# A change to a kernel

A Trainium2 kernel in raw Bass. Each change is traced through the code before it is run; then its result is given, and at the end why.

## The inputs

The reference program's inputs, by name, type and shape:

~~~text
x: float32 [128, 64, 1024]
itok_B_3_7: int32 [128]
itok_B_4_50: int32 [128]
L0_cond_A: float32 [8, 1024, 16]
L0_cond_B: float32 [8, 16, 1024]
L0_attn_bv_q: float32 [4, 256]
L0_attn_bv_k: float32 [4, 256]
L0_attn_bv_v: float32 [4, 256]
L0_cond2_A: float32 [64, 1024, 16]
L0_cond2_B: float32 [64, 16, 1024]
L0_ffn_W_res: float32 [16, 1024]
L0_ffn_W_pre: float32 [4, 1024]
L0_ffn_W_post: float32 [4, 1024]
L0_ffn_H_res_base: float32 [4, 4]
L0_ffn_H_pre_base: float32 [4]
L0_ffn_H_post_base: float32 [4]
L0_ffn_gate: float32 [1]
L0_ffn_W_branch: float32 [256, 256]
~~~

## The kernel

This version passes the check below. Parts that the changes do not touch are left out, as marked.

~~~python
from contextlib import ExitStack
import concourse.bass as bass
from concourse import mybir
ALU = mybir.AluOpType
ACT = mybir.ActivationFunctionType
AX = mybir.AxisListType.X
F32 = mybir.dt.float32
I32 = mybir.dt.int32
U32 = mybir.dt.uint32
P = 128
B, T, D = 128, 64, 1024
H, HD, R = 4, 256, 16
NA1, NA2 = 8, 64
NPAIR = B // 2
NGRP = NPAIR // 4
NBODY = NGRP // 2
NCH = D // P
NLG = 24 + R
TAU = 0.1
EPS = 1.1920929e-07
SCALE = 4.0 * float(HD) ** -0.5
CP = 16
NCHAIN = 2
NBATCH = NPAIR // (CP * NCHAIN)
HALF = 50
PER_BODY = 24
BPB = NBODY // NBATCH
C_ID, C_SEL, C_MQ, C_MR, C_M8, C_M4, C_CAU, C_EYE = 0, 128, 192, 194, 196, 204, 208, 272
NCON = 288
def program(nc, io):
    with ExitStack() as ctx:
        def sb(name, shape, dt=F32):
            return ctx.enter_context(nc.sbuf_tensor(name, shape, dt))
        def sem(name, n=None):
            if n is None:
                return ctx.enter_context(nc.semaphore(name))
            return [ctx.enter_context(nc.semaphore(f"{name}{i}")) for i in range(n)]
        tab_m = nc.dram_tensor("tab_m", [NA1 * R, H * R], F32).ap()
        tab_c = nc.dram_tensor("tab_c", [NA1 * R * NA2, H * R], F32).ap()
        tab_lg = nc.dram_tensor("tab_lg", [NA2 * R, NLG], F32).ap()
        tab_av = nc.dram_tensor("tab_av", [NA1 * R, D], F32).ap()
        tab_t2 = nc.dram_tensor("tab_t2", [NA2, P, HD], F32).ap()
# ... lines 43 to 64 left out
        brow = sb("brow", [P, 2, 2, D])
        bt = sb("bt", [P, 2, 2, NCH, P])
        cbuf = sb("cbuf", [P, 8192])
        a2_tab = cbuf[:, :]
        ut = cbuf[:, 0:4096].rearrange("p (u j c) -> p u j c", u=2, j=4)
        t2 = cbuf[:, 4096:8192].rearrange("p (u k c) -> p u k c", u=2, k=8)
        av = sb("av", [P, 2, D])
        soft = sb("soft", [P, 2, 4, H * T])
        prob = sb("prob", [P, 2, 4, H * T])
        c_stage = soft[:, :, :, :].rearrange("p u j c -> p (u j c)")
        obd = sb("obd", [P, 2, H * P])
        ubuf = sb("ubuf", [P, 2, H * P])
        mbd = sb("mbd", [P, 2, H, P])
        cbd = sb("cbd", [P, 2, H, 4 * R])
        lbd = sb("lbd", [P, 2, 4 * NLG])
        bn1 = sb("bn1", [P, 2, P])
# ... lines 81 to 98 left out
        ps = ctx.enter_context(nc.psum_tensor("ps", [P, 8, 512], F32))
# ... lines 100 to 104 left out
        wbr = ubuf[:, 1, :]
        bvt = sb("bvt", [H, 3, HD])
        bst = sb("bst", [H, 3, HD])
        bal = sb("bal", [H, 4])
        vqc = sb("vqc", [P, 2, 2, H])
        mst = mbd[:, 0, :, :]
        c24 = mbd[0:24, :, :, :].rearrange("p u h c -> p (u h c)")
        ws = av[:, :, :].rearrange("p u (j c) -> p u j c", j=H)
        eps_c = sb("eps_c", [P, 1])
        idx_av = sb("idx_av", [P, 2], U32)
        mout = cbd[:, 0, 0, :]
        lgs = prob[:, 0, :, :].rearrange("p j c -> p (j c)")
        lgo = prob[:, 1, :, :].rearrange("p j c -> p (j c)")
        in_con = sem("in_con"); in_ids = sem("in_ids"); in_a1 = sem("in_a1"); in_b2 = sem("in_b2")
        in_a2 = sem("in_a2"); in_w = sem("in_w"); in_bv = sem("in_bv"); in_h = sem("in_h")
        bind = sem("bind"); bind_t = sem("bind_t"); bind_c = sem("bind_c")
        a1_scaled = sem("a1_scaled"); vrow = sem("vrow"); avt_made = sem("avt_made")
        tm_mm = sem("tm_mm"); tm_mask = sem("tm_mask"); tm_made = sem("tm_made")
        tc_mm = sem("tc_mm"); tc_ev = sem("tc_ev"); tc_out = sem("tc_out")
        tl_mm = sem("tl_mm"); tl_ev = sem("tl_ev"); tl_t = sem("tl_t"); tl_ev2 = sem("tl_ev2")
        tw_mm = sem("tw_mm"); tw_ev = sem("tw_ev")
        tw_out = sem("tw_out", 2)
        tab_out = sem("tab_out"); tg_out = sem("tg_out"); gate_ok = sem("gate_ok")
        gexp = sem("gexp"); link_ok = sem("link_ok"); ix_ok = sem("ix_ok", 2)
        idx_ok = sem("idx_ok"); nx_ok = sem("nx_ok", 2); t2_copy = sem("t2_copy"); zeros_ok = sem("zeros_ok")
        x_in = sem("x_in", 4); b_in = sem("b_in", 2); rows_in = sem("rows_in", 2)
        wt_mm = sem("wt_mm", 2); wt_ok = sem("wt_ok", 2); cp_ok = sem("cp_ok", 2)
        xb_mm = sem("xb_mm", 2); bn_ok = sem("bn_ok", 2);
# ... lines 133 to 146 left out
        f_mm = sem("f_mm", 4); f_ok = sem("f_ok", 4); out_ok = sem("out_ok", 4)
        def bc(ap, axis, shape):
            return ap.unsqueeze(axis).broadcast_to(shape)
        block = ctx.enter_context(nc.Block())
        @block.sync
        def _(sp):
            sp.dma_start(ids[:, :], io["ids2"].unsqueeze(0)).then_inc(in_ids, 16)
            sp.dma_start(bvt[:, :, :], io["bv"].rearrange("k h c -> h k c")).then_inc(in_bv, 16)
            sp.dma_start(con[:, :], io["con"]).then_inc(in_con, 16)
            sp.dma_start(rowno[:, :], io["rowno"]).then_inc(in_con, 16)
            sp.dma_start(id1r[:, :], io["id1r"]).then_inc(in_con, 16)
            sp.dma_start(id2r[:, :], io["id2r"]).then_inc(in_con, 16)
            sp.dma_start(a1c, io["a1c"]).then_inc(in_a1, 16)
            sp.dma_start(a1t, io["a1t"]).then_inc(in_a1, 16)
            sp.dma_start(b2_tab.rearrange("p (i c) -> p i c", i=NA2),
                         io["b2g"].rearrange("i p c -> p i c")).then_inc(in_b2, 16)
            sp.dma_start(wct, io["wct"]).then_inc(in_w, 16)
            sp.dma_start(wbr.rearrange("p (k c) -> p k c", k=2),
                         io["w_branch"].rearrange("(k p) c -> p k c", p=P)).then_inc(in_w, 16)
            sp.dma_start(a2_tab, io["a2c"]).then_inc(in_a2, 16)
            for k, w in enumerate(("h_res", "h_pre", "h_post")):
                n0, n1 = (0, 16, 20, 24)[k:k + 2]
                sp.dma_start(base24[:, n0:n1], bass.AP(io[w].tensor, 0, [[0, P], [1, n1 - n0]])
                             ).then_inc(in_h, 16)
            sp.dma_start(gate[:, 0:1], bass.AP(io["gate"].tensor, 0, [[0, P], [1, 1]])
                         ).then_inc(in_h, 16)
            sp.dma_start(tab_t2[:, 0:H * R, :], io["a2t"]).then_inc(t2_copy, 16)
            sp.wait_ge(avt_made, 2)
            sp.dma_start(tab_av, a1t).then_inc(tab_out, 16)
            sp.wait_ge(tm_made, 1)
            sp.dma_start(tab_m, mout).then_inc(tab_out, 16)
            for k in range(2):
                sp.wait_ge(tc_ev, 8 * (k + 1))
                sp.dma_start(tab_c.rearrange("(p i) c -> p i c", p=P)[:, 32 * k:32 * k + 32, :],
                             c_stage.rearrange("p (i c) -> p i c", c=H * R)).then_inc(tc_out, 16)
                sp.wait_ge(tc_out, 16 * (k + 1))
            sp.wait_ge(tl_ev2, 8)
            sp.dma_start(tab_lg.rearrange("(k p) c -> p k c", p=P)[:, :, 0:24],
                         lgo[:, 0:8 * 24].rearrange("p (k c) -> p k c", c=24)).then_inc(tg_out, 16)
            sp.wait_ge(tl_ev, 3)
            gram = tab_lg.rearrange("(i k s r) c -> k s r i c", k=4, s=2, r=R)
            for k in range(4):
                for s in range(2):
                    p0 = (2 * k + s) * R
                    sp.dma_start(gram[k, s, :, :, 24:NLG],
                                 lgs[p0:p0 + R, 0:256].rearrange("p (i s c) -> p s i c", s=2, c=R)
                                 [:, s]).then_inc(tg_out, 16)
            sp.wait_ge(tc_mm, 16)
            def load_a(body, first=False):
                for u in range(2):
                    if not first:
                        sp.wait_ge(xb_mm[u], 2 * body)
                    for k in range(2):
                        sp.dma_start(xt[:, u, 2 * k:2 * k + 2, :],
                                     io["x"][bass.ds(((body * 2 + u) * 2 + k) * 2, 2)]
                                     .rearrange("n p c -> p n c")).then_inc(x_in[2 * u + k], 16)
            load_a(0, first=True)
# ... lines 204 to 206 left out
            def adapters(u, body):
                return [sp.value_load(ids[0:1, bass.ds((body * 2 + u) * 8 + q, 1)], min_val=0,
                                      max_val=NA2 - 1) for q in range(8)]
            def load_t2(u, i2):
                for q in range(8):
                    sp.dma_start(t2[:, u, q, :],
                                 tab_t2[bass.ds(i2[q], 1)].rearrange("i k c -> (i k) c")
                                 ).then_inc(t2_in[u], 16)
            def load_x(u, body, first=False):
                for k in range(2):
                    if not first:
                        sp.wait_ge(out_ok[2 * u + k], 16 * body)
                    sp.dma_start(xt[:, u, 2 * k:2 * k + 2, :],
                                 io["xrow"][bass.ds(((body * 2 + u) * 2 + k) * 2, 2)]
                                 .rearrange("n p c -> p n c")).then_inc(x_in[2 * u + k], 16)
            def store_c(u, body):
                for k in range(2):
                    for j in (2 * k, 2 * k + 1):
                        sp.wait_ge(f_ok[j], 4 * body + 2 * u + 2)
                    sp.dma_start(io["out"][bass.ds(((body * 2 + u) * 2 + k) * 2, 2)]
                                 .rearrange("n p c -> p n c"),
                                 xt[:, u, 2 * k:2 * k + 2, :]).then_inc(out_ok[2 * u + k], 16)
            for u in range(2):
                sp.wait_ge(xb_mm[u], 2 * NBODY)
                sp.wait_ge(tw_out[u], 16 * 16)
            sp.wait_ge(t2_copy, 16)
            sp.wait_ge(tw_mm, 32)
            for u in range(2):
                load_t2(u, adapters(u, 0))
                load_x(u, 0, first=True)
            with sp.Fori(0, NBODY - 1) as body:
# ... lines 238 to 247 left out
        def _(pe):
            pe.wait_ge(in_con, 64)
            pe.wait_ge(bind, 1)
            for w in range(2):
                for k in range(2):
                    mm = pe.transpose(ps[:, 0, (2 * w + k) * H:(2 * w + k + 1) * H],
                                      bst[:, w, k * P:(k + 1) * P], ident[0:H, 0:H])
            mm.then_inc(bind_t, 1)
            for h in range(H):
                mm = pe.matmul(ps[:, 1 + h // 2, (h % 2) * HD:(h % 2 + 1) * HD],
                               ident[0:H, h:h + 1].broadcast_to([H, P]), bst[:, 1, :],
                               start=True, stop=True)
            mm.then_inc(vrow, 1)
            pe.wait_ge(a1_scaled, 2)
            for h in range(H):
                for k in range(2):
                    c = (2 * h + k) * P
                    mm = pe.matmul(ps[:, 3, h * P:(h + 1) * P], a1qk[:, c:c + P], a1c[:, c:c + P],
                                   start=(k == 0), stop=(k == 1))
            mm.then_inc(tm_mm, 1)
            pe.wait_ge(in_b2, 16)
            b2v = b2_tab.rearrange("p (i k r) -> p i k r", i=NA2, k=NCH)
            n = 0
            for half in range(2):
                for h in range(H):
                    for s in range(2):
                        if n >= 4:
                            pe.wait_ge(tc_ev, n - 3)
                        for k in range(2):
                            c = 2 * h + k
                            mm = pe.matmul(ps[:, 4 + n % 4, 0:HD], a1v[:, c * P:(c + 1) * P],
                                           b2v[:, 32 * half + 16 * s:32 * half + 16 * s + 16, c, :],
                                           start=(k == 0), stop=(k == 1))
                        mm.then_inc(tc_mm, 1)
                        n += 1
            pe.wait_ge(in_w, 32)
# ... lines 284 to 286 left out
            for s in range(2):
                for c in range(NCH):
                    mm = pe.matmul(ps[0:24, s, :], wct[:, c * 24:(c + 1) * 24],
                                   a2_tab[:, c * D + s * 512:c * D + (s + 1) * 512],
                                   start=(c == 0), stop=(c == NCH - 1))
                mm.then_inc(tl_mm, 1)
            for i in range(8):
                for c in range(NCH):
                    for k in range(4):
                        a = a2_tab[:, c * D + (4 * i + k) * 2 * R:c * D + (4 * i + k + 1) * 2 * R]
                        mm = pe.matmul(ps[32 * k:32 * k + 32, 2, i * 2 * R:(i + 1) * 2 * R], a, a,
                                       start=(c == 0), stop=(c == NCH - 1))
            mm.then_inc(tl_mm, 1)
            pe.wait_ge(tl_ev, 2)
            for k in range(8):
                mm = pe.matmul(ps[:, 0, k * 24:(k + 1) * 24],
                               c24[:, k * P:(k + 1) * P], ident[0:24, 0:24],
                               start=True, stop=True)
            mm.then_inc(tl_t, 1)
            pe.wait_ge(tc_ev, 16)
            for g in range(8):
                for j in range(H):
# ... lines 309 to 311 left out
                    for k in range(2):
                        c = 2 * j + k
                        mm = pe.matmul(ps[:, 4 + j, 0:HD],
                                       a2_tab[:, c * D + g * P:c * D + (g + 1) * P],
                                       wbr[:, k * HD:(k + 1) * HD], start=(k == 0), stop=(k == 1))
                    mm.then_inc(tw_mm, 1)
            def turn_b(u, body, first=False):
                pe.wait_ge(b_in[u], 32 * (body + 1))
                for w in range(2):
                    for k in range(2):
                        if not (first and u == 0 and w == 0):
                            pe.wait_ge(wt_ok[k], 4 * body + 2 * u + w)
                        for c in range(4):
                            mm = pe.transpose(ps[:, k, c * P:(c + 1) * P],
                                              brow[:, u, w, (4 * k + c) * P:(4 * k + c + 1) * P],
                                              ident)
                        mm.then_inc(wt_mm[k], 1)
            def xb(u, w, body, first=False):
                if w == 0:
# ... lines 331 to 336 left out
                for c in range(NCH):
                    for j in range(4):
                        mm = pe.matmul(ps[32 * j:32 * j + 32, 2 + u, w * P:(w + 1) * P],
                                       bt[:, u, w, c, 32 * j:32 * j + 32],
                                       xt[:, u, j, c * P:(c + 1) * P],
                                       start=(c == 0), stop=(c == NCH - 1))
                mm.then_inc(xb_mm[u], 1)
            def turn(u, body):
                pe.wait_ge(bn_ok[u], 2 * body + 2)
                pe.transpose(ps[:, 2 + u, 256:384], btc[:, u, 0:P], ident)
            def query(u, body):
                pe.wait_ge(cp_ok[u], body + 1)
                pe.wait_ge(bd_ok[u], 3 * body + 1)
                for h in range(H):
                    mm = pe.matmul(ps[:, 2 + u, h * T:(h + 1) * T], mbd[:, u, h, :],
                                   btc[:, u, P:P + T], start=True, stop=True)
                mm.then_inc(q_mm[u], 1)
            def score(u, body, first=False):
                pe.wait_ge(q_ok[u], body + 1)
                if not (first and u == 0):
                    pe.wait_ge(s_min[1 - u], 2 * body + 2 * u)
                for j in range(4):
                    pe.matmul(ps[:, 4 + j, 0:H * T], btc[32 * j:32 * j + 32, u, 0:P],
                              qt[32 * j:32 * j + 32, u, :], start=True,
                              stop=True).then_inc(s_mm[u], 1)
            def attend(u, body):
                pe.wait_ge(p_ok[u], 2 * body + 2)
                pe.wait_ge(bt_ok[u], body + 1)
                for j in range(4):
                    pe.matmul(ps[32 * j:32 * j + 32, 2 + u, 0:H * T],
                              bn1[:, u, 32 * j:32 * j + 32], prob[:, u, j, :], start=True,
                              stop=True).then_inc(o_mm[u], 1)
            def cross(u, body):
                pe.wait_ge(obd_ok[u], body + 1)
                pe.wait_ge(oc_ok[u], body + 1)
                pe.wait_ge(bd_ok[u], 3 * body + 2)
                for h in range(H):
                    pe.matmul(ps[:, 2 + u, 256:320], obd[:, u, h * P:(h + 1) * P],
                              cbd[:, u, h, :], start=(h == 0), stop=False)
                pe.matmul(ps[:, 2 + u, 256:320], xb2[:, u, :], select, start=False,
                          stop=True).then_inc(c_mm[u], 1)
            def turn2(u, body):
                pe.wait_ge(b2_ok[u], body + 1)
                pe.wait_ge(u2_ok[u], body + 1)
                pe.transpose(ps[:, 2 + u, 320:448], bn2[:, u, :], ident).then_inc(b2t_mm[u], 1)
            def logit(u, body):
                pe.wait_ge(b2t_ok[u], body + 1)
                pe.wait_ge(bd_ok[u], 3 * body + 3)
                pe.matmul(ps[:, 2 + u, 0:4 * NLG], b2t[:, u, :], lbd[:, u, :], start=True,
                          stop=True).then_inc(lg_mm[u], 1)
            def slot(f, b, first=False):
                if f:
                    turn_b(*f, first)
                    xb(f[0], 0, f[1], first)
                if b:
                    attend(*b)
                if f:
                    xb(f[0], 1, f[1])
                if b:
                    cross(*b)
                if f:
                    turn(*f)
                    query(*f)
                if b:
                    turn2(*b)
                if f:
                    score(*f, first)
                if b:
                    logit(*b)
            def body_a(body, first=False, last=False):
                slot((1, body), (0, body), first)
                slot(None if last else (0, body + 1), (1, body))
# ... lines 409 to 416 left out
            def turn_u(u, k, body, first=False):
                for j in (2 * k, 2 * k + 1):
                    n = 4 * u + j
                    pe.wait_ge(u_ok[j % 2], 4 * body + n // 2 + 1)
                    if not (first and n < 2):
                        pe.wait_ge(ut_ok[j % 2], 4 * body + n // 2)
                    for h in range(H):
                        mm = pe.transpose(ps[:, j % 2, h * P:(h + 1) * P],
                                          ubuf[:, j % 2, h * P:(h + 1) * P], ident)
                    mm.then_inc(ut_mm[j % 2], 1)
            def final(u, half, body, first=False):
                if half == 0:
                    pe.wait_ge(t2_in[u], 128 * (body + 1))
                    pe.wait_ge(av_in[u], 16 * (body + 1))
                    pe.wait_ge(ob_ok[u], body + 1)
                for j in range(4):
                    if half == 0 and j < 2:
                        pe.wait_ge(ut_ok[0], 4 * body + 2 * u + j + 1)
                        pe.wait_ge(ut_ok[1], 4 * body + 2 * u + j + 1)
                    if not (first and u == 0 and half == 0):
                        pe.wait_ge(f_ok[j], 4 * body + 2 * u + half)
                    for h in range(2):
                        n = 2 * half + h
                        for q in range(2):
                            pe.matmul(ps[64 * q:64 * q + 64, 4 + j, h * HD:(h + 1) * HD],
                                      ut[:, u, j, n * P + 64 * q:n * P + 64 * q + 64],
                                      t2[:, u, 2 * j + q, :], start=(h == 0), stop=False,
                                      skip_group_check=True)
                for h in range(2):
                    n = 2 * half + h
                    for j in range(4):
                        rows = slice(32 * j, 32 * j + 32)
                        mm = pe.matmul(ps[:, 4 + j, h * HD:(h + 1) * HD],
                                       obd[rows, u, n * P:(n + 1) * P],
                                       av[rows, u, n * HD:(n + 1) * HD], start=False,
                                       stop=True, skip_group_check=True)
                        if h == 1:
                            mm.then_inc(f_mm[j], 1)
            def body_c(body, first=False, last=False):
                final(0, 0, body, first)
                turn_u(1, 0, body)
                final(0, 1, body)
                turn_u(1, 1, body)
                final(1, 0, body)
                if not last:
                    turn_u(0, 0, body + 1)
                final(1, 1, body)
                if not last:
                    turn_u(0, 1, body + 1)
            for u in range(2):
# ... lines 467 to 476 left out
        @block.scalar
        def _(act):
            act.preload_act_table_set("natural_log_exp_and_others")
            for n in range(16):
                act.wait_ge(tc_mm, n + 1)
                half, h, s = n // 8, (n // 2) % 4, n % 2
                if n == 8:
                    act.wait_ge(tc_out, 16)
                dst = c_stage.rearrange("p (i h r) -> p i h r", h=H, r=R)[:, 16 * s:16 * s + 16, h, :]
                act.activation(dst, ps[:, 4 + n % 4, 0:HD].rearrange("p (i r) -> p i r", r=R),
                               ACT.Copy).then_inc(tc_ev, 1)
            act.wait_ge(in_h, 64)
            act.activation(gate[:, 1:2], gate[:, 0:1], ACT.Abs).then_inc(gexp, 1)
            act.wait_ge(gexp, 1)
            act.activation(gate[:, 2:3], gate[:, 1:2], ACT.Exp, scale=-1.0).then_inc(gexp, 1)
            for s in range(2):
                act.wait_ge(tl_mm, s + 1)
                act.activation(c24[:, s * 512:(s + 1) * 512], ps[0:24, s, :], ACT.Copy
                               ).then_inc(tl_ev, 1)
            act.wait_ge(tl_mm, 3)
            act.activation(lgs[:, 0:256], ps[:, 2, 0:256], ACT.Copy).then_inc(tl_ev, 1)
            act.wait_ge(tl_t, 1)
            for k in range(8):
                act.activation(lgo[:, k * 24:(k + 1) * 24], ps[:, 0, k * 24:(k + 1) * 24],
                               ACT.Copy).then_inc(tl_ev2, 1)
            aw = tab_t2.rearrange("i (w j r) c -> w i j r c", w=2, j=H)[1]
            for g in range(8):
                if g >= 2:
                    act.wait_ge(tw_out[g % 2], 16 * 4 * (g // 2))
                for j in range(H):
                    act.wait_ge(tw_mm, 4 * g + j + 1)
                    act.activation(ws[:, g % 2, j, :], ps[:, 4 + j, 0:HD], ACT.Copy
                                   ).then_inc(tw_ev, 1)
                for j in range(H):
                    act.wait_ge(tw_ev, 4 * g + j + 1)
                    act.dma_start(aw[8 * g:8 * g + 8, j], ws[:, g % 2, j, :]
                                  ).then_inc(tw_out[g % 2], 16)
            def copy_b(u, w, body, first=False):
                act.wait_ge(wt_mm[0], 4 * body + 2 * u + w + 1)
                if not first:
                    act.wait_ge(xb_mm[u], 2 * body)
                act.activation(bt[:, u, w, 0:4, :], ps[:, 0, :].rearrange(
                    "p (k c) -> p k c", k=4), ACT.Copy).then_inc(wt_ok[0], 1)
            def turned(u, body, first=False):
                act.wait_ge(q_mm[u], body + 1)
                if not first:
                    act.wait_ge(o_mm[u], 4 * body)
                act.activation(bn1[:, u, :], ps[:, 2 + u, 256:384], ACT.Copy).then_inc(bt_ok[u], 1)
            def query(u, body):
                act.wait_ge(q_mm[u], body + 1)
                act.activation(qt[:, u, :], ps[:, 2 + u, 0:256], ACT.Copy).then_inc(q_ok[u], 1)
            def sigmoid(u, k, body):
                act.wait_ge(s_mm[u], 4 * body + 2 * k + 2)
                w = soft[:, u, 2 * k:2 * k + 2, :]
                e = 2 * body + k + 1
                act.activation(w, ps[:, 4 + 2 * k:6 + 2 * k, 0:H * T], ACT.Abs).then_inc(s_abs[u], 1)
                act.wait_ge(s_abs[u], e)
                act.activation(w, w, ACT.Exp, scale=-1.0).then_inc(s_e[u], 1)
                act.wait_ge(s_e[u], e)
                act.activation(w, w, ACT.Ln, bias=1.0).then_inc(s_ln[u], 1)
            def weight(u, k, body):
                e = 2 * body + k + 1
                act.wait_ge(s_min[u], e)
                w = prob[:, u, 2 * k:2 * k + 2, :]
                act.activation(w, w, ACT.Exp).then_inc(s_exp[u], 1)
            def keep_o(u, body):
                act.wait_ge(o_mm[u], 4 * body + 4)
                act.wait_ge(obd_ok[u], body + 1)
                act.activation(o_all[:, bass.ds(2 * body + u, 1), :],
                               ps[:, 2 + u, 0:H * T].unsqueeze(1), ACT.Copy).then_inc(oc_ok[u], 1)
            def turned2(u, body):
                act.wait_ge(b2t_mm[u], body + 1)
                act.activation(b2t[:, u, :], ps[:, 2 + u, 320:448], ACT.Copy).then_inc(b2t_ok[u], 1)
            def sums(c):
                return st[:, c, :].rearrange("p (t j k) -> p t j k", j=4, k=4)[:, :, :, 3]
            def k_ratio(c, n, batch):
                act.wait_ge(k_dif[c], batch * 99 + n + 1)
                act.activation(rho[:, c, :].rearrange("p (t i j) -> p t i j", i=4, j=4)[:, :, :, 1:4],
                               dif[:, c, 0:3 * CP].rearrange("p (t j) -> p t j", j=3)
                               .unsqueeze(2).broadcast_to([P, CP, 4, 3]), ACT.Exp
                               ).then_inc(k_rho[c], 1)
            def k_steps(m0, m1, nb, batch):
                for m in range(m0, m1):
                    for c in range(NCHAIN):
                        act.wait_ge(k_sum[c], batch * 99 + nb + m + 1)
                        act.activation((lcol if m % 2 == 0 else lrow)[:, c, :]
                                       .rearrange("p (t j) -> p t j", j=4), sums(c), ACT.Ln
                                       ).then_inc(k_ln[c], 1)
                    for c in range(NCHAIN):
                        k_ratio(c, nb + m, batch)
            def k_matrix(c, done):
                z = zz[:, c, :].rearrange("p (t i j) -> p t j i", i=4, j=4)
                act.activation(kc[:, c, :].rearrange("p (t j i) -> p t j i", i=4, j=4), z, ACT.Exp)
                act.activation(kr[:, c, :], zz[:, c, :], ACT.Exp).then_inc(done[c], 1)
# ... lines 571 to 605 left out
            def slot(f, b, first=False, k=lambda m0, m1: None):
                if b:
                    sigmoid(b[0], 0, b[1])
                k(0, 1)
                if f:
                    copy_b(f[0], 0, f[1], first)
                k(1, 2)
                if b:
                    sigmoid(b[0], 1, b[1])
                k(2, 3)
                if f:
                    copy_b(f[0], 1, f[1], first)
                k(3, 4)
                if b:
                    weight(b[0], 0, b[1])
                k(4, 5)
                if b:
                    weight(b[0], 1, b[1])
                k(5, 8)
                if b:
                    keep_o(*b)
                k(8, 10)
                if f:
                    query(*f)
                    turned(*f, first)
                k(10, 11)
                if b:
                    turned2(*b)
                k(11, 12)
            def body_a(body, nb=None, batch=0, first=False, last=False):
                def k(n):
                    if nb is None:
                        return lambda m0, m1: None
                    return lambda m0, m1: k_steps(n + m0, n + m1, nb, batch)
                slot((1, body), (0, body), first, k(0))
                slot(None if last else (0, body + 1), (1, body), False, k(12))
            def turned_u(u, j, body, first=False):
                b, n = j % 2, 4 * u + j
                act.wait_ge(ut_mm[b], 4 * body + n // 2 + 1)
                if not first:
                    act.wait_ge(f_mm[j], 4 * body + 2 * u - 2)
                act.activation(ut[:, u, j, :], ps[:, b, :], ACT.Copy).then_inc(ut_ok[b], 1)
            def body_c(body, nb=None, batch=0, first=False, last=False):
                for n in range(8):
                    if n < 4:
                        turned_u(1, n, body, first)
                    elif not last:
                        turned_u(0, n - 4, body + 1)
                    if nb is not None:
                        k_steps(3 * n, 3 * n + 3, nb, batch)
            slot((0, 0), None, first=True)
            body_a(0, first=True)
            with act.Fori(1, BPB) as i:
                body_a(i)
            k_start(0)
            with act.Fori(0, 2) as i:
                body_a(BPB + i, 1 + i * PER_BODY, 0)
# ... lines 663 to 679 left out
        def _(dve):
# ... lines 681 to 684 left out
            def link(ins):
                n_link[0] += 1
                ins.then_inc(link_ok, 1)
                dve.wait_ge(link_ok, n_link[0])
# ... lines 689 to 724 left out
            dve.tensor_reduce(mout.rearrange("p (h r) -> p h r", h=H),
                              mst.rearrange("p h (i r) -> p h r i", r=R), AX, ALU.add
                              ).then_inc(tm_made, 1)
            idx_m, idx_c, idx_l = (idx[:, :, k] for k in range(3))
            link(dve.scalar_tensor_tensor(out=idx_m, in0=id1r[:, :], scalar=float(R),
# ... lines 730 to 751 left out
            def copy_b(u, w, body, first=False):
                dve.wait_ge(wt_mm[1], 4 * body + 2 * u + w + 1)
                if not first:
                    dve.wait_ge(xb_mm[u], 2 * body)
                dve.tensor_copy(bt[:, u, w, 4:8, :], ps[:, 1, :].rearrange(
                    "p (k c) -> p k c", k=4)).then_inc(wt_ok[1], 1)
            def split(u, body, first=False):
                for w, dst in enumerate((btc, xb2)):
                    dve.wait_ge(xb_mm[u], 2 * body + 2)
                    if not first:
                        dve.wait_ge(c_mm[u], body)
                    dve.tensor_tensor(dst[:, u, 0:P].rearrange("p (q t) -> p q t", q=2),
                                      ps[:, 2 + u, w * P:(w + 1) * P]
                                      .rearrange("p (q t) -> p q t", q=2), mr, ALU.mult
                                      ).then_inc(bn_ok[u], 1)
                dve.wait_ge(bn_ok[u], 2 * body + 1)
                dve.tensor_tensor(btc[:, u, P:P + T], btc[:, u, 0:T], btc[:, u, T:P], ALU.add
                                  ).then_inc(cp_ok[u], 1)
            def minus(u, k, body):
                dve.wait_ge(s_ln[u], 2 * body + k + 1)
                dve.scalar_tensor_tensor(out=prob[:, u, 2 * k:2 * k + 2, :],
                                         in0=ps[:, 4 + 2 * k:6 + 2 * k, 0:H * T], scalar=0.0,
                                         in1=soft[:, u, 2 * k:2 * k + 2, :], op0=ALU.min,
                                         op1=ALU.subtract).then_inc(s_min[u], 1)
            def diag_o(u, body):
                dve.wait_ge(o_mm[u], 4 * body + 4)
                dve.tensor_tensor(obd[:, u, :].rearrange("p (h q t) -> p h q t", h=H, q=2),
                                  bc(ps[:, 2 + u, 0:256].rearrange("p (h t) -> p h t", h=H), 2,
                                     [P, H, 2, T]),
                                  con[:, C_MR:C_MR + 2].unsqueeze(1).unsqueeze(3)
                                  .broadcast_to([P, H, 2, T]), ALU.mult).then_inc(obd_ok[u], 1)
            def u2(u, body):
                dve.wait_ge(c_mm[u], body + 1)
                v = ps[:, 2 + u, 256:320].rearrange("p (j r) -> p j r", r=R)
                dve.tensor_tensor(bn2[:, u, :].rearrange("p (j q r) -> p j q r", q=2, r=R),
                                  bc(v, 2, [P, 4, 2, R]), mq, ALU.mult).then_inc(b2_ok[u], 1)
                dve.tensor_copy(u2_all[:, bass.ds((2 * body + u) * 4, 4), :], v
                                ).then_inc(u2_ok[u], 1)
# ... lines 790 to 802 left out
            def k_diff(c, n, batch, row):
                dve.wait_ge(k_ln[c], batch * 99 + n + 1)
                src = (lrow if row else lcol)[:, c, :].rearrange("p (t j) -> p t j", j=4)
                dve.tensor_tensor(dif[:, c, 0:3 * CP].rearrange("p (t j) -> p t j", j=3),
                                  src[:, :, 1:4], src[:, :, 0:3], ALU.subtract
                                  ).then_inc(k_dif[c], 1)
            def k_scan(c, n, batch, row):
                dve.wait_ge(k_rho[c], batch * 99 + n)
                dve.tensor_tensor_scan(st[:, c, :], rho[:, c, :], (kr if row else kc)[:, c, :],
                                       0.0, ALU.mult, ALU.add).then_inc(k_sum[c], 1)
            def k_steps(m0, m1, nb, batch):
                for m in range(m0, m1):
                    for c in range(NCHAIN):
                        k_scan(c, nb + m, batch, m % 2 == 1)
                    for c in range(NCHAIN):
                        k_diff(c, nb + m, batch, m % 2 == 1)
# ... lines 819 to 925 left out
            def slot(f, b, first=False, k=lambda m0, m1: None):
                k(0, 1)
                if f:
                    copy_b(f[0], 0, f[1], first)
                k(1, 2)
                if b:
                    minus(b[0], 0, b[1])
                k(2, 3)
                if f:
                    copy_b(f[0], 1, f[1], first)
                k(3, 4)
                if b:
                    minus(b[0], 1, b[1])
                k(4, 7)
                if b:
                    diag_o(*b)
                k(7, 9)
                if f:
                    split(*f, first)
                k(9, 10)
                if b:
                    u2(*b)
                k(10, 12)
                if b:
                    logits(*b, first)
            def body_a(body, nb=None, batch=0, first=False, last=False):
                def k(n):
                    if nb is None:
                        return lambda m0, m1: None
                    return lambda m0, m1: k_steps(n + m0, n + m1, nb, batch)
                slot((1, body), (0, body), first, k(0))
                slot(None if last else (0, body + 1), (1, body), False, k(12))
            def add(u, half, j, body):
                dve.wait_ge(f_mm[j], 4 * body + 2 * u + half + 1)
                if half == 0:
                    dve.wait_ge(x_in[2 * u + j // 2], 16 * (NBODY + body + 1))
                v = xt[:, u, j, half * 512:(half + 1) * 512]
                dve.tensor_tensor(v, v, ps[:, 4 + j, :], ALU.add).then_inc(f_ok[j], 1)
            def body_c(body, nb=None, batch=0):
                for n in range(16):
                    add(n // 8, n // 4 % 2, n % 4, body)
                    if nb is not None:
                        k_steps(3 * n // 2, 3 * (n + 1) // 2, nb, batch)
            slot((0, 0), None, first=True)
            body_a(0, first=True)
            with dve.Fori(1, BPB) as i:
                body_a(i)
            k_start(0)
            with dve.Fori(0, 2) as i:
                body_a(BPB + i, 1 + i * PER_BODY, 0)
# ... lines 976 to 989 left out
        def _(pool):
            def fetch_b(u):
                for w, src in enumerate(("b1r", "b2r")):
                    pool.indirect_dma_start(
                        brow[:, u, w, :], None, io[src],
                        bass.IndirectOffsetOnAxis(idx_now[:, u, 2 * w:2 * w + 1], 0)
                        ).then_inc(b_in[u], 16)
            def fetch_rows(u):
                for k, (dst, tab) in enumerate(((m_g, tab_m), (c_g, tab_c), (lg_g, tab_lg))):
                    pool.indirect_dma_start(dst[:, u, :], None, tab,
                                            bass.IndirectOffsetOnAxis(idx_now[:, u, k:k + 1], 0)
                                            ).then_inc(rows_in[u], 16)
            pool.wait_ge(idx_ok, 2)
            for u in range(2):
                pool.tensor_copy(idx_now[:, u, :], idx[:, u, :]).then_inc(nx_ok[u], 1)
                pool.wait_ge(nx_ok[u], 1)
                fetch_b(u)
            pool.wait_ge(tab_out, 32)
            pool.wait_ge(tc_out, 32)
            pool.wait_ge(tg_out, 144)
            fetch_rows(0)
            fetch_rows(1)
            m8 = con[:, C_M8:C_M8 + 8]
            m4 = con[:, C_M4:C_M4 + 4]
            def spread_m(u, body, first=False):
                pool.wait_ge(rows_in[u], 48 * (body + 1))
                if not first:
                    pool.wait_ge(q_mm[u], body)
                pool.tensor_tensor(mbd[:, u, :, :].rearrange("p h (k r) -> p h k r", r=R),
                                   bc(m_g[:, u, :].rearrange("p (h r) -> p h r", r=R), 2,
                                      [P, H, 8, R]),
                                   m8.unsqueeze(1).unsqueeze(3).broadcast_to([P, H, 8, R]),
                                   ALU.mult).then_inc(bd_ok[u], 1)
# ... lines 1023 to 1035 left out
            def mask(u, k, body):
                pool.wait_ge(s_exp[u], 2 * body + k + 1)
                v = prob[:, u, 2 * k:2 * k + 2, :].rearrange("p j (h t) -> p (j h) t", h=H)
                pool.tensor_tensor(v, v, bc(con[:, C_CAU:C_CAU + T], 1, [P, 2 * H, T]), ALU.mult
                                   ).then_inc(p_ok[u], 1)
            def next_rows(u, body, first):
                pool.wait_ge(b_in[u], 32 * (body + 1))
                for k in range(2):
                    pool.wait_ge(wt_mm[k], 4 * body + 2 * u + 2)
                pool.tensor_copy(idx_now[:, u, :], idx[:, bass.ds(2 * body + 2 + u, 1), :]
                                 .rearrange("p g k -> p (g k)")).then_inc(nx_ok[u], 1)
                pool.wait_ge(nx_ok[u], body + 2)
                pool.wait_ge(bd_ok[u], 3 * (body + 1))
            def slot(f, b, first=False, fetch=True):
                if f:
                    spread_m(*f, first)
                    spread_cl(*f, first)
                    if fetch:
                        next_rows(*f, first)
                if b:
                    mask(b[0], 0, b[1])
                    mask(b[0], 1, b[1])
                if f and fetch:
                    fetch_b(f[0])
                    fetch_rows(f[0])
            def body_a(body, first=False, last=False, next_last=False):
                slot((1, body), (0, body), first, fetch=not last)
                slot(None if last else (0, body + 1), (1, body), fetch=not next_last)
# ... lines 1064 to 1069 left out
            def attn_rows(u, body, first=False):
                g = bass.ds(2 * body + u, 1)
                if not first:
                    pool.wait_ge(f_mm[3], 4 * body + 2 * u - 2)
                    pool.wait_ge(av_in[u], 16 * body)
                pool.tensor_copy(idx_av[:, u:u + 1], idx[:, g, 0]).then_inc(ix_ok[u], 1)
# ... lines 1076 to 1084 left out
            def spread_u2(u, j, body, first=False):
                b, n = j % 2, 4 * u + j
                pair = bass.ds((2 * body + u) * 4 + j, 1)
                if not (first and n < 2):
                    pool.wait_ge(ut_mm[b], 4 * body + n // 2)
                pool.tensor_tensor(ubuf[:, b, :].rearrange("p (k r) -> p k r", r=R),
                                   bc(d_all[:, pair, :].rearrange("p g k -> p (g k)"), 2,
                                      [P, 32, R]),
                                   u2_all[:, pair, :].broadcast_to([P, 32, R]), ALU.mult
                                   ).then_inc(u_ok[b], 1)
            def rows_and_u(u, body, first=False):
                for j in range(4):
                    spread_u2(u, j, body, first)
                attn_rows(u, body, first)
            def body_c(body, first=False, last=False):
                rows_and_u(1, body, first)
                if not last:
                    rows_and_u(0, body + 1)
            for u in range(2):
                pool.wait_ge(c_mm[u], NBODY)
                pool.wait_ge(oc_ok[u], NBODY)
                pool.wait_ge(u2_ok[u], NBODY)
                pool.wait_ge(tw_out[u], 16 * 16)
            for batch in range(NBATCH):
                for c in range(NCHAIN):
                    pool.wait_ge(d_ok[c], 2 * (batch + 1))
                b0, first = batch * BPB, batch == 0
                rows_and_u(0, b0, first)
                body_c(b0, first)
# ... lines 1114 to 1131 left out
def kernel(**inputs):
# ... lines 1133 to 1139 left out
    i1, i2 = v["itok_B_3_7"], v["itok_B_4_50"]
    def rows(i):
        return np.repeat(i.reshape(NGRP, 8).T, R, axis=0)
    def by_channel(w):
        return w.reshape(w.shape[0], R, NCH, P).transpose(0, 3, 2, 1)
# ... lines 1145 to 1162 left out
    io = {k: nc.dram_tensor(f"in_{k}", a.shape, mybir.dt.from_np(a.dtype), kind="ExternalInput").ap()
          for k, a in arrays.items()}
    io["out"] = nc.dram_tensor("out", (NPAIR, P, D), F32, kind="ExternalOutput").ap()
# ... lines 1166 to 1169 left out
~~~

## The check

Each version is built for the chip and then run in the instruction-level simulator with its race detector on. The run must end, and the outputs must be finite and agree with the reference within bounds. A version can fail by a data race, a semaphore race, a deadlock, NaN or inf, wrong values, a read of memory that it has not written, or a refusal by the build. The simulator fills memory that was never written with NaN and refuses most reads of bytes that still belong to an earlier tile.

## Change 1, to the kernel above

~~~diff
--- before.py
+++ after.py
@@ -71,7 +71,7 @@
         av = sb("av", [P, 2, D])
         soft = sb("soft", [P, 2, 4, H * T])
         prob = sb("prob", [P, 2, 4, H * T])
-        c_stage = soft[:, :, :, :].rearrange("p u j c -> p (u j c)")
+        c_stage = bt[:, :, :, :, :].rearrange("p u w k c -> p (u w k c)")
         obd = sb("obd", [P, 2, H * P])
         ubuf = sb("ubuf", [P, 2, H * P])
         mbd = sb("mbd", [P, 2, H, P])
@@ -109,7 +109,9 @@
         vqc = sb("vqc", [P, 2, 2, H])
         mst = mbd[:, 0, :, :]
         c24 = mbd[0:24, :, :, :].rearrange("p u h c -> p (u h c)")
-        ws = av[:, :, :].rearrange("p u (j c) -> p u j c", j=H)
+        ws = [av[:, u, :].rearrange("p (j c) -> p j c", j=H) for u in range(2)]
+        ws += [soft[:, u, :, :].rearrange("p j c -> p (j c)").rearrange("p (j c) -> p j c", j=H)
+               for u in range(2)]
         eps_c = sb("eps_c", [P, 1])
         idx_av = sb("idx_av", [P, 2], U32)
         mout = cbd[:, 0, 0, :]
@@ -123,7 +125,7 @@
         tc_mm = sem("tc_mm"); tc_ev = sem("tc_ev"); tc_out = sem("tc_out")
         tl_mm = sem("tl_mm"); tl_ev = sem("tl_ev"); tl_t = sem("tl_t"); tl_ev2 = sem("tl_ev2")
         tw_mm = sem("tw_mm"); tw_ev = sem("tw_ev")
-        tw_out = sem("tw_out", 2)
+        tw_out = sem("tw_out", 4)
         tab_out = sem("tab_out"); tg_out = sem("tg_out"); gate_ok = sem("gate_ok")
         gexp = sem("gexp"); link_ok = sem("link_ok"); ix_ok = sem("ix_ok", 2)
         idx_ok = sem("idx_ok"); nx_ok = sem("nx_ok", 2); t2_copy = sem("t2_copy"); zeros_ok = sem("zeros_ok")
@@ -170,16 +172,12 @@
                              ).then_inc(in_h, 16)
             sp.dma_start(gate[:, 0:1], bass.AP(io["gate"].tensor, 0, [[0, P], [1, 1]])
                          ).then_inc(in_h, 16)
-            sp.dma_start(tab_t2[:, 0:H * R, :], io["a2t"]).then_inc(t2_copy, 16)
             sp.wait_ge(avt_made, 2)
             sp.dma_start(tab_av, a1t).then_inc(tab_out, 16)
             sp.wait_ge(tm_made, 1)
             sp.dma_start(tab_m, mout).then_inc(tab_out, 16)
-            for k in range(2):
-                sp.wait_ge(tc_ev, 8 * (k + 1))
-                sp.dma_start(tab_c.rearrange("(p i) c -> p i c", p=P)[:, 32 * k:32 * k + 32, :],
-                             c_stage.rearrange("p (i c) -> p i c", c=H * R)).then_inc(tc_out, 16)
-                sp.wait_ge(tc_out, 16 * (k + 1))
+            sp.wait_ge(tc_ev, 16)
+            sp.dma_start(tab_c.rearrange("(p i) c -> p (i c)", p=P), c_stage).then_inc(tc_out, 16)
             sp.wait_ge(tl_ev2, 8)
             sp.dma_start(tab_lg.rearrange("(k p) c -> p k c", p=P)[:, :, 0:24],
                          lgo[:, 0:8 * 24].rearrange("p (k c) -> p k c", c=24)).then_inc(tg_out, 16)
@@ -191,6 +189,7 @@
                     sp.dma_start(gram[k, s, :, :, 24:NLG],
                                  lgs[p0:p0 + R, 0:256].rearrange("p (i s c) -> p s i c", s=2, c=R)
                                  [:, s]).then_inc(tg_out, 16)
+            sp.dma_start(tab_t2[:, 0:H * R, :], io["a2t"]).then_inc(t2_copy, 16)
             sp.wait_ge(tc_mm, 16)
             def load_a(body, first=False):
                 for u in range(2):
@@ -228,7 +227,8 @@
                                  xt[:, u, 2 * k:2 * k + 2, :]).then_inc(out_ok[2 * u + k], 16)
             for u in range(2):
                 sp.wait_ge(xb_mm[u], 2 * NBODY)
-                sp.wait_ge(tw_out[u], 16 * 16)
+                for k in range(2):
+                    sp.wait_ge(tw_out[2 * u + k], 16 * 8)
             sp.wait_ge(t2_copy, 16)
             sp.wait_ge(tw_mm, 32)
             for u in range(2):
@@ -429,29 +429,30 @@
                     pe.wait_ge(t2_in[u], 128 * (body + 1))
                     pe.wait_ge(av_in[u], 16 * (body + 1))
                     pe.wait_ge(ob_ok[u], body + 1)
-                for j in range(4):
-                    if half == 0 and j < 2:
-                        pe.wait_ge(ut_ok[0], 4 * body + 2 * u + j + 1)
-                        pe.wait_ge(ut_ok[1], 4 * body + 2 * u + j + 1)
-                    if not (first and u == 0 and half == 0):
-                        pe.wait_ge(f_ok[j], 4 * body + 2 * u + half)
+                for k in range(2):
+                    if half == 0:
+                        pe.wait_ge(ut_ok[0], 4 * body + 2 * u + k + 1)
+                        pe.wait_ge(ut_ok[1], 4 * body + 2 * u + k + 1)
+                    for j in (2 * k, 2 * k + 1):
+                        if not (first and u == 0 and half == 0):
+                            pe.wait_ge(f_ok[j], 4 * body + 2 * u + half)
+                        for h in range(2):
+                            n = 2 * half + h
+                            for q in range(2):
+                                pe.matmul(ps[64 * q:64 * q + 64, 4 + j, h * HD:(h + 1) * HD],
+                                          ut[:, u, j, n * P + 64 * q:n * P + 64 * q + 64],
+                                          t2[:, u, 2 * j + q, :], start=(h == 0), stop=False,
+                                          skip_group_check=True)
                     for h in range(2):
                         n = 2 * half + h
-                        for q in range(2):
-                            pe.matmul(ps[64 * q:64 * q + 64, 4 + j, h * HD:(h + 1) * HD],
-                                      ut[:, u, j, n * P + 64 * q:n * P + 64 * q + 64],
-                                      t2[:, u, 2 * j + q, :], start=(h == 0), stop=False,
-                                      skip_group_check=True)
-                for h in range(2):
-                    n = 2 * half + h
-                    for j in range(4):
-                        rows = slice(32 * j, 32 * j + 32)
-                        mm = pe.matmul(ps[:, 4 + j, h * HD:(h + 1) * HD],
-                                       obd[rows, u, n * P:(n + 1) * P],
-                                       av[rows, u, n * HD:(n + 1) * HD], start=False,
-                                       stop=True, skip_group_check=True)
-                        if h == 1:
-                            mm.then_inc(f_mm[j], 1)
+                        for j in (2 * k, 2 * k + 1):
+                            rows = slice(32 * j, 32 * j + 32)
+                            mm = pe.matmul(ps[:, 4 + j, h * HD:(h + 1) * HD],
+                                           obd[rows, u, n * P:(n + 1) * P],
+                                           av[rows, u, n * HD:(n + 1) * HD], start=False,
+                                           stop=True, skip_group_check=True)
+                            if h == 1:
+                                mm.then_inc(f_mm[j], 1)
             def body_c(body, first=False, last=False):
                 final(0, 0, body, first)
                 turn_u(1, 0, body)
@@ -480,15 +481,15 @@
             for n in range(16):
                 act.wait_ge(tc_mm, n + 1)
                 half, h, s = n // 8, (n // 2) % 4, n % 2
-                if n == 8:
-                    act.wait_ge(tc_out, 16)
-                dst = c_stage.rearrange("p (i h r) -> p i h r", h=H, r=R)[:, 16 * s:16 * s + 16, h, :]
+                i0 = 32 * half + 16 * s
+                dst = c_stage.rearrange("p (i h r) -> p i h r", h=H, r=R)[:, i0:i0 + 16, h, :]
                 act.activation(dst, ps[:, 4 + n % 4, 0:HD].rearrange("p (i r) -> p i r", r=R),
                                ACT.Copy).then_inc(tc_ev, 1)
             act.wait_ge(in_h, 64)
             act.activation(gate[:, 1:2], gate[:, 0:1], ACT.Abs).then_inc(gexp, 1)
             act.wait_ge(gexp, 1)
             act.activation(gate[:, 2:3], gate[:, 1:2], ACT.Exp, scale=-1.0).then_inc(gexp, 1)
+            act.wait_ge(tm_made, 1)
             for s in range(2):
                 act.wait_ge(tl_mm, s + 1)
                 act.activation(c24[:, s * 512:(s + 1) * 512], ps[0:24, s, :], ACT.Copy
@@ -501,16 +502,16 @@
                                ACT.Copy).then_inc(tl_ev2, 1)
             aw = tab_t2.rearrange("i (w j r) c -> w i j r c", w=2, j=H)[1]
             for g in range(8):
-                if g >= 2:
-                    act.wait_ge(tw_out[g % 2], 16 * 4 * (g // 2))
+                if g >= 4:
+                    act.wait_ge(tw_out[g % 4], 16 * 4)
                 for j in range(H):
                     act.wait_ge(tw_mm, 4 * g + j + 1)
-                    act.activation(ws[:, g % 2, j, :], ps[:, 4 + j, 0:HD], ACT.Copy
+                    act.activation(ws[g % 4][:, j, :], ps[:, 4 + j, 0:HD], ACT.Copy
                                    ).then_inc(tw_ev, 1)
                 for j in range(H):
                     act.wait_ge(tw_ev, 4 * g + j + 1)
-                    act.dma_start(aw[8 * g:8 * g + 8, j], ws[:, g % 2, j, :]
-                                  ).then_inc(tw_out[g % 2], 16)
+                    act.dma_start(aw[8 * g:8 * g + 8, j], ws[g % 4][:, j, :]
+                                  ).then_inc(tw_out[g % 4], 16)
             def copy_b(u, w, body, first=False):
                 act.wait_ge(wt_mm[0], 4 * body + 2 * u + w + 1)
                 if not first:
@@ -653,6 +654,9 @@
                         turned_u(0, n - 4, body + 1)
                     if nb is not None:
                         k_steps(3 * n, 3 * n + 3, nb, batch)
+            act.wait_ge(tc_out, 16)
+            for k in range(4):
+                act.wait_ge(tw_out[k], 16 * 8)
             slot((0, 0), None, first=True)
             body_a(0, first=True)
             with act.Fori(1, BPB) as i:
@@ -966,6 +970,7 @@
                     add(n // 8, n // 4 % 2, n % 4, body)
                     if nb is not None:
                         k_steps(3 * n // 2, 3 * (n + 1) // 2, nb, batch)
+            dve.wait_ge(tc_out, 16)
             slot((0, 0), None, first=True)
             body_a(0, first=True)
             with dve.Fori(1, BPB) as i:
@@ -1005,7 +1010,7 @@
                 pool.wait_ge(nx_ok[u], 1)
                 fetch_b(u)
             pool.wait_ge(tab_out, 32)
-            pool.wait_ge(tc_out, 32)
+            pool.wait_ge(tc_out, 16)
             pool.wait_ge(tg_out, 144)
             fetch_rows(0)
             fetch_rows(1)
@@ -1104,7 +1109,8 @@
                 pool.wait_ge(c_mm[u], NBODY)
                 pool.wait_ge(oc_ok[u], NBODY)
                 pool.wait_ge(u2_ok[u], NBODY)
-                pool.wait_ge(tw_out[u], 16 * 16)
+                for k in range(2):
+                    pool.wait_ge(tw_out[2 * u + k], 16 * 8)
             for batch in range(NBATCH):
                 for c in range(NCHAIN):
                     pool.wait_ge(d_ok[c], 2 * (batch + 1))
~~~

### Trace

1. Hunks in order.
 - `c_stage`: from `soft` (2048 fp32) to `bt` (2·2·8·128 = 4096 fp32).
 - `ws`: from two slots in `av` to four, two in `av` and two in `soft`.
 - `tw_out`: from 2 to 4 semaphores.
 - SP: the a2t copy moves later, and the two `tab_c` stores become one after `tc_ev` 16.
 - SP phase C entry: `tw_out` waits of 128 on four semaphores.
 - PE `final`: j is taken in pairs k, over banks 4 to 7.
 - ACT setup: the `tc_out` wait is removed, offset `i0` and a `tm_made` wait are added, and `ws` has four slots.
 - ACT and DVE: waits are added before the first slot.
 - Pool: `tc_out` 16, and `tw_out` waits of 128.

2. Does the full table fit and land in order? `tab_c` has 8192 rows of 64, so 4096 fp32 per partition, exactly `bt`. With n=0, `i0`=0, h=0. With n=7, half=0, h=3, s=1, `i0`=16. With n=15, `i0`=48, h=3. The destination `[:, i0:i0+16, h, :]` is [128,16,16], like its PSUM source. PE's columns start at `32 * half + 16 * s`, the same index. The store `"(p i) c -> p (i c)"` places row 64p+i at offset 64i, matching the old layout.

3. Who else touches `bt`? The printed runtime writers are ACT `copy_b` (chunks 0:4) and DVE `copy_b` (4:8). Both could otherwise overwrite `c_stage` during the store. Before `slot((0, 0), ...)`, ACT has `act.wait_ge(tc_out, 16)` and DVE has `dve.wait_ge(tc_out, 16)`. Only one DMA increments `tc_out`, so 16 means all of it landed. PE reads `bt` only after `wt_ok` values that follow.

4. Could a setup operand (`a1c`, `a1t`, `a1qk`, `a1v`) live in `bt`? Their definitions are left out. These operands cannot be placed from the printed lines.

5. What ordering went with the removed `act.wait_ge(tc_out, 16)`? SP issued that store only after `avt_made` 2 and `tm_made` 1, so ACT and later operations inherited both. `c24` covers `mbd[0:24]`, and `mst` is `mbd[:, 0]`, read by the DVE reduce that increments `tm_made`. ACT writing `c24` early would race with it. The added `act.wait_ge(tm_made, 1)` stands before the first `c24` write and closes that pair.

6. PE inherited the same ordering: at n=12 it waits `tc_ev` 9, formerly beyond the store wait. Now PE can reach the `tl` matmuls in banks 0, 1 and 2 without it. Banks 1 and 2 held the `vrow` product, whose DVE readers are left out. Lines 284 to 286, directly before those matmuls, are left out too and may hold the wait. The printed lines show no unordered pair, but this remains a real exposure. Bank 3 is not written again in the printed `tl` lines.

7. Do the new `ws` slots rotate safely? For g=0..3 the slots are fresh: two in `av`, two in `soft`, where `c_stage` no longer lies. At g=4, `tw_out[0]` ≥ 64 means the four DMAs of g=0, each 16, have completed; no g=4 DMA has been issued. At g=7, `tw_out[3]` ≥ 64 likewise. Final totals are 2·4·16 = 128, matching every `16 * 8`. Each view is [128,4,256], and each DMA follows its own `tw_ev` wait.

8. When is `soft` next written? By `sigmoid` in ACT's `body_a`. ACT waits all four `tw_out` values before the slots, so the reads out of `soft` have finished. For `av`, Pool waits `tw_out[2*u+k]` for k=0,1 in both u, covering all four. SP does the same before `load_t2`, so the adapter rows in `tab_t2` are complete.

9. The a2t copy writes rows 0:64 of `tab_t2`; ACT's `aw` is w=1, rows 64:128. They are disjoint in DRAM. SP still waits `t2_copy` 16 before `load_t2`. Issue order is not used as a completion guarantee.

10. Do the early waits create a cycle? DVE's `tc_out` wait needs SP's store, which needs `tc_ev` 16 from ACT, `avt_made` and `tm_made` from DVE's earlier setup, and PE's sixteen groups. ACT's `tm_made` wait comes after its sixteen evacuations. ACT's final `tw_out` waits are for its own DMAs. No printed edge leads back.

11. In `final`, do the `ut` waits still cover the reads? For u=0, k=0, both `ut_ok` reach 4·body+1, covering j=0 and 1; k=1 requires +2, covering j=2 and 3. For u=1 the values are +3 and +4, matching `n // 2 + 1` for n=4..7. Half 1 reuses the same data.

12. Does the pairing damage accumulation? Within bank 4+j the order stays h=0, q=0 and 1 with start, h=1 without start, then the two `av` products. The Trainium skill's PSUM page says a start clears the bits of the whole bank on the written quadrants, so h=1 overwrites first and both `av` products add. A middle case, k=1, starts only banks 6 and 7. DVE may then read bank 4 after `f_mm[0]`, a different bank. The next half waits `f_ok[j]` before rewriting it.

13. Does `f_mm[j]` now come too early for a buffer's reuse? `turned_u` rewrites only `ut[:, u, j]`, last read before `f_mm[j]`. For u=1 at body b its target 4b is the previous body's last half. `attn_rows` waits `f_mm[3]`, still the last product; the Trainium skill states that matmuls complete in program order. SP's reload of `t2` is in lines 238 to 247, left out. A wait there on `f_mm[0]` or `f_mm[1]` would no longer cover all j, but one on `f_mm[3]` would.

14. Weighing: no certain failure appears. The riskiest new access is the `bt` staging, closed by the `tc_out` waits on ACT and DVE; the residual possibilities are the hidden PE waits of step 6 and the hidden reload wait of step 13, either of which would show as a data race. The visible dependencies are matched, so a pass is forecast.

Verdict before the run: it passes the check (chance of passing: 77 in 100).

### Result

The version passed the check.

## Why change 1 passed

A near version failed with a semaphore race:

~~~text
SemaphoreRace: Activation (I-3291) waits for semaphore $126 tw_out0 >= 64, which can be met by Activation (I-3235) (incremented it to 16), Activation (I-3237) (incremented it to 32), Activation (I-3239) (incremented it to 48), Activation (I-3241) (incremented it to 64) and also by Activation (I-3267) (incremented it to 80), Activation (I-3269) (incremented it to 96), Activation (I-3271) (incremented it to 112), Activation (I-3273) (incremented it to 128): on hardware the wait may pass after either.
~~~

From that version to this one:

~~~diff
--- before.py
+++ after.py
@@ -126,5 +126,5 @@
         tl_mm = sem("tl_mm"); tl_ev = sem("tl_ev"); tl_t = sem("tl_t"); tl_ev2 = sem("tl_ev2")
         tw_mm = sem("tw_mm"); tw_ev = sem("tw_ev")
-        tw_out = sem("tw_out", 2)
+        tw_out = sem("tw_out", 4)
         tab_out = sem("tab_out"); tg_out = sem("tg_out"); gate_ok = sem("gate_ok")
         gexp = sem("gexp"); link_ok = sem("link_ok"); ix_ok = sem("ix_ok", 2)
@@ -228,5 +228,6 @@
             for u in range(2):
                 sp.wait_ge(xb_mm[u], 2 * NBODY)
-                sp.wait_ge(tw_out[u], 16 * 16)
+                for k in range(2):
+                    sp.wait_ge(tw_out[2 * u + k], 16 * 8)
             sp.wait_ge(t2_copy, 16)
             sp.wait_ge(tw_mm, 32)
@@ -503,5 +504,5 @@
             for g in range(8):
                 if g >= 4:
-                    act.wait_ge(tw_out[g % 2], 16 * 4 * (g // 2 - 1))
+                    act.wait_ge(tw_out[g % 4], 16 * 4)
                 for j in range(H):
                     act.wait_ge(tw_mm, 4 * g + j + 1)
@@ -511,5 +512,5 @@
                     act.wait_ge(tw_ev, 4 * g + j + 1)
                     act.dma_start(aw[8 * g:8 * g + 8, j], ws[g % 4][:, j, :]
-                                  ).then_inc(tw_out[g % 2], 16)
+                                  ).then_inc(tw_out[g % 4], 16)
             def copy_b(u, w, body, first=False):
                 act.wait_ge(wt_mm[0], 4 * body + 2 * u + w + 1)
@@ -655,6 +656,6 @@
                         k_steps(3 * n, 3 * n + 3, nb, batch)
             act.wait_ge(tc_out, 16)
-            for k in range(2):
-                act.wait_ge(tw_out[k], 16 * 16)
+            for k in range(4):
+                act.wait_ge(tw_out[k], 16 * 8)
             slot((0, 0), None, first=True)
             body_a(0, first=True)
@@ -1109,5 +1110,6 @@
                 pool.wait_ge(oc_ok[u], NBODY)
                 pool.wait_ge(u2_ok[u], NBODY)
-                pool.wait_ge(tw_out[u], 16 * 16)
+                for k in range(2):
+                    pool.wait_ge(tw_out[2 * u + k], 16 * 8)
             for batch in range(NBATCH):
                 for c in range(NCHAIN):
~~~

The most fragile place is the recycling of the four `ws` slots. Each group g issues four DMAs, each adding 16 to its semaphore, and group g+4 must not overwrite the slot until all four have landed. With `tw_out[g % 4]` the only increments issued before the wait at g=4..7 come from group g-4: 4·16 = 64, exactly what `act.wait_ge(tw_out[g % 4], 16 * 4)` asks. So 64 can only mean that this slot is free.

The near version had four slots on two semaphores. Before the wait at g=4, groups 0 and 2 had both added to `tw_out0`, possibly up to 128, while the wait asked for 64. The message names exactly this: `tw_out0 >= 64` can be met by the increments to 64 and "also by" those to 80, 96, 112 and 128. Some of group 2's increments could stand in for group 0's, and `ws[0]` could be overwritten while still being read.

The rule comes from the message. The Trainium skill's DMA page supports it: DMAs in flight sharing one semaphore can fill each other's count, and it advises one semaphore for each in-flight slot. The totals then become 2·4·16 = 128 per semaphore, as `16 * 8` asks in the SP, ACT and Pool waits. The chip itself was not run.

The trace in hindsight. Step 7 decided it: it counted 64 for group 0's four DMAs and noted "no g=4 DMA has been issued". That held in the near version too; what the near version lacked is that no other group, there group 2, adds to the same semaphore before the wait without being ordered after the increments that the wait counts. The step did not say that one semaphore per slot is the reason. Recounted, its 64 and 128 hold, as do the 4096 fp32 of step 2 and the `ut_ok` targets of step 11.

Steps 4, 6 and 13 rested on left-out lines: the placement of the `a1` operands, the waits before the `tl` matmuls, and the reload of `t2`. The pass settles these doubts for the simulator's race detector only; the hidden lines that close them remain unseen.

To carry over. When a staging buffer gains slots that are drained by DMA, check that every increment which a reuse wait does not count is ordered after that wait or after the increments it counts; one semaphore for each slot in flight achieves this here, because the increments issued before each reuse wait add up to exactly the value it asks for.
